# A change to a kernel

A Trainium2 kernel in raw Bass. Each change is traced through the code before it is run; then its result is given, and at the end why.

## The inputs

From the reference program:

~~~python
kernel_name = 'mk_adaln_ffn_d1_seqx_r8_032b1b'
_drawn_inputs = setup_inputs
def setup_inputs(seed: int=0):
    np.random.seed(seed)
    _w = jnp.asarray
    def _rec_inputs():
        import jax
        import jax.numpy as jnp
        _rk = jax.random.key(seed)
        x = -8.015e-05 + 0.9999 * jax.random.normal(jax.random.fold_in(_rk, 1), (64, 32, 256), jnp.float32)
        _lenS = 32 - jax.random.randint(jax.random.fold_in(_rk, 7), (64,), 0, max(1, 32 // 4) + 1, jnp.int32)
        _lenS2 = 32 - jax.random.randint(jax.random.fold_in(_rk, 8), (64,), 0, max(1, 32 // 4) + 1, jnp.int32)
        cond_1024 = 0.00191187 + 0.999416 * jax.random.normal(jax.random.fold_in(_rk, 11), (64, 128), jnp.float32)
        return (x, cond_1024)
    x, cond_1024 = _rec_inputs()
    def _L0_cond_setup():
        import jax, jax.numpy as jnp
        import numpy as np
        B, N, V_DIM, Q_DIM = (32, 100, 256, 128)
        key = jax.random.key(seed)
        k1, k2, k3, k4 = jax.random.split(key, 4)
        v = jax.random.normal(k1, (B, N, V_DIM), dtype=jnp.float32)
        q = jax.random.normal(k2, (B, Q_DIM), dtype=jnp.float32)
        W3 = jax.random.normal(k3, (Q_DIM, V_DIM), dtype=jnp.float32) * (1.0 / np.sqrt(Q_DIM))
        b3 = jnp.zeros((V_DIM,), dtype=jnp.float32)
        W2 = jax.random.normal(k4, (V_DIM, V_DIM), dtype=jnp.float32) * (1.0 / np.sqrt(V_DIM))
        b2 = jnp.zeros((V_DIM,), dtype=jnp.float32)
        return {'v': v, 'q': q, 'W3': W3, 'b3': b3, 'W2': W2, 'b2': b2}
    _L0_cond_all = _L0_cond_setup()
    _L0_cond_in = {k: v for k, v in _L0_cond_all.items() if k in ('W3', 'b3', 'W2', 'b2')}
    del _L0_cond_all
    def _L0_ffn_setup():
        import jax, jax.numpy as jnp
        import numpy as np
        from jax import lax
        H = 256
        I = 176
        E = 16
        TOP_K = 6
        IS = 2 * I
        def _swiglu(x, w13_, w2_):
            gu = x @ w13_.T
            g, u = jnp.split(gu, 2, axis=-1)
            return jax.nn.silu(g) * u @ w2_.T
        key = jax.random.key(seed)
        ks = jax.random.split(key, 6)
        return {'hidden_states': jax.random.normal(ks[0], (1, 256, H), jnp.float32), 'gate_w': jax.random.normal(ks[1], (E, H), jnp.float32) * 0.02, 'w13': jax.random.normal(ks[2], (E, 2 * I, H), jnp.float32) * 0.02, 'w2': jax.random.normal(ks[3], (E, H, I), jnp.float32) * 0.02, 'sw13': jax.random.normal(ks[4], (2 * IS, H), jnp.float32) * 0.02, 'sw2': jax.random.normal(ks[5], (H, IS), jnp.float32) * 0.02}
    _L0_ffn_all = _L0_ffn_setup()
    _L0_ffn_in = {k: v for k, v in _L0_ffn_all.items() if k in ('gate_w', 'w13', 'w2', 'sw13', 'sw2')}
    del _L0_ffn_all
    return {'x': x, 'cond_1024': cond_1024, 'L0_cond_W3': _L0_cond_in['W3'], 'L0_cond_b3': _L0_cond_in['b3'], 'L0_cond_W2': _L0_cond_in['W2'], 'L0_cond_b2': _L0_cond_in['b2'], 'L0_ffn_gate_w': _L0_ffn_in['gate_w'], 'L0_ffn_w13': _L0_ffn_in['w13'], 'L0_ffn_w2': _L0_ffn_in['w2'], 'L0_ffn_sw13': _L0_ffn_in['sw13'], 'L0_ffn_sw2': _L0_ffn_in['sw2']}
def setup_inputs(seed=0):
    import zlib
    import numpy as np
    out = dict(_drawn_inputs(seed))
    spreads = {'L0_cond_b3': (0.0, 0.1), 'L0_cond_b2': (0.0, 0.8)}
    factors = {}
    for name, (base, spread) in spreads.items():
        noise = np.random.default_rng([zlib.crc32(name.encode()), seed]).standard_normal(out[name].shape)
        drawn = base * np.exp(spread * noise) if base else spread * noise
        out[name] = jnp.asarray(drawn.astype(out[name].dtype))
    for name, factor in factors.items():
        out[name] = (out[name] * factor).astype(out[name].dtype)
    return out
~~~

## The kernel

This version passes the check below. Parts that the changes do not touch are left out, as marked.

~~~python
from contextlib import ExitStack
import concourse.bass as bass
from concourse import mybir
from concourse.alu_op_type import AluOpType as ALU
P = 128
F32 = mybir.dt.float32
F32R = mybir.dt.float32r
BF16 = mybir.dt.bfloat16
F16 = mybir.dt.float16
I32 = mybir.dt.int32
U32 = mybir.dt.uint32
ACT = mybir.ActivationFunctionType
AX = mybir.AxisListType
RING = 4
LAG = 6
AHEAD = 3
def reuse(eng, sem, value):
    if not (isinstance(value, int) and value <= 0):
        eng.wait_ge(sem, value)
def adaln_moe_ffn(nc, x_rows, xT, qT, w3, b3, w2c, b2, gateT, w13T, w2T, sw13T, sw2T,
                  ident, tri, ones, iota_e, iota_h, iota_p, token1, out, top_k):
    T, H = x_rows.shape
    KC = H // P
    B = qT.shape[1]
    N = T // B
    E = gateT.shape[2]
    I2 = w13T.shape[3]
    I = I2 // 2
    IC = I // KC
    SJ = sw2T.shape[1]
    GT = 512
    NG = T // GT
    BG = GT // N
    TG = GT // P
    TT = T // P
    TK = TT * top_k
# ... lines 37 to 47 stand in the diff
            return ctx.enter_context(nc.sbuf_tensor(name, shape, dt))
        def sem(name):
            return ctx.enter_context(nc.semaphore(name))
        w13_hi = sb("w13_hi", [P, E, KC, I2], F32R)
        w13_lo = sb("w13_lo", [P, E, KC, I2], F32R)
        w2_hi = sb("w2_hi", [IC, E, KC, H], F32R)
# ... lines 54 to 60 stand in the diff
        sil, hid_e = sil_h[:, 0:2], sil_h[:, 2:4]
        a_hi = sb("a_hi", [IC, 2, KC * P], F32R)
        a_lo = sb("a_lo", [IC, 2, KC * P], F32R)
        y_sb = sb("y_sb", [P, RING, H])
        gidx = sb("gather_index", [P, RING], U32)
        sidx = sb("scatter_index", [P, RING], U32)
# ... lines 67 to 80 stand in the diff
        sel = carve(SEL)
        OH = HALF * P // 2
        OH2 = HALF * NT
        lo1 = [sel[:, b * (OH + OH2):][:, 0:OH].bitcast(F16).rearrange("p (m n) -> p m n", m=HALF) for b in range(2)]
        hi1 = [sel[:, b * (OH + OH2) + OH:][:, 0:OH2].bitcast(F16).rearrange("p (m v n) -> p m v n", m=HALF, v=2)
               for b in range(2)]
        early = [carve(KC * GT) for _ in range(EARLY)]
# ... lines 88 to 100 stand in the diff
        shifted = r_words(0, TE).rearrange("p (t e) -> p t e", e=E)
        expd = r_words(TE, TE).rearrange("p (t e) -> p t e", e=E)
        score = r_words(2 * TE, TE).rearrange("p (t e) -> p t e", e=E)
        slot_te = r_words(0, TE).rearrange("p (t e) -> p t e", e=E)
        top = r_words(3 * TE, TT * 8).rearrange("p (t k) -> p t k", k=8)
        topi = r_words(3 * TE + TT * 8, TT * 8).bitcast(U32).rearrange("p (t k) -> p t k", k=8)
        w_tok = sb("w_tok", [P, TT, top_k])
# ... lines 108 to 114 stand in the diff
        esm = sb("esm", [P, 6, E])
        esi = sb("esi", [P, 2, E], I32)
        te_p = sb("te_p", [P, 1])
        te = sb("te", [1, NT + 2 * RING], I32)
        idx_f = r_words(TE, 2 * NT).rearrange("p (v n) -> p v n", v=2)
        idx_t = r_words(2 * TE, 2 * NT).rearrange("p (v n) -> p v n", v=2)
# ... lines 121 to 126 stand in the diff
        iota_e_sb = sb("iota_e_sb", [P, E])
        iota_h_sb = sb("iota_h_sb", [P, P], F16)
        iota_p_sb = sb("iota_p_sb", [P, 1])
        token1_sb = sb("token1_sb", [P, TT])
        q_sb = sb("q_sb", [P, B])
        w3_sb = sil_h[:, 0:2].rearrange("p a n -> p (a n)")[:, 0:H]
        vsum = sil_h[:, 2:4].rearrange("p a n -> p (a n)")[:, 0:2 * KC * BG].rearrange("p (b k n) -> p b k n", b=2, k=KC)
        qemb = sb("qemb", [P, KC, B])
        b3_sb = sb("b3_sb", [P, KC])
# ... lines 136 to 142 stand in the diff
        ps_h, ps_y = [h_y[:, 0], h_y[:, 1]], [h_y[:, 2], h_y[:, 3]]
        ps_rank, ps_logit, ps_idx = ps_h[0], ps_h[1], ps_h[1]
        s_q = sem("q_loaded")
        s_c1 = sem("w2c_gate_loaded")
        s_c2 = sem("constants_loaded")
        s_sw = sem("shared_weights_loaded")
        s_xin = [sem(f"x_group_loaded{g}") for g in range(NG)]
        s_raw = [sem(f"raw_weights_loaded{i}") for i in range(RAWN)]
# ... lines 151 to 155 left out
        s_cond = sem("cond_in_psum")
        s_hid = sem("hid_ready")
        s_gate = sem("logits_in_psum")
        s_tr = sem("hid_transposed")
        s_row = sem("hid_rows_ready")
        s_rowst = sem("hid_rows_stored")
        s_late = sem("late_hid_stored")
        s_v = sem("vector_step")
# ... lines 164 to 171 left out
        s_idxps = sem("indices_in_psum")
        s_idx = sem("indices_ready")
        s_zero = sem("zeros_set")
        s_sgu = sem("shared_gate_up_in_psum")
# ... lines 176 to 182 stand in the diff
        s_xgin = [sem(f"x_gathered{i}") for i in range(RING)]
        s_t1 = sem("x_transposed")
        s_xhi = sem("x_hi_ready")
        s_xlo = sem("x_lo_ready")
        s_gu = sem("gate_up_in_psum")
        s_sil = sem("silu_ready")
        s_h = sem("h_ready")
        s_t2 = sem("h_transposed")
        s_ahi = sem("a_hi_ready")
        s_alo = sem("a_lo_ready")
        s_yps = sem("y_in_psum")
        s_yout = sem("y_ready")
# ... lines 195 to 204 stand in the diff
            for q in rounds[:1]:
                args = (begin(q),) if begin else ()
                for r in range(RING):
                    body(q * RING + r, r, q, *args)
            with eng.Fori(1, NT // RING) as q:
# ... lines 210 to 212 left out
            for q in rounds[NT // RING:]:
# ... lines 214 to 216 left out
        def live(t):
            return not isinstance(t, int) or 0 <= t < NT
        PIECES = [(e, part, k) for e in range(E) for part in range(2) for k in range(KC)]
        def raw_piece(n):
            e, part, k = PIECES[n]
            r = n % RAWN
            return raw[:, r, 0:I2] if part == 0 else raw[0:IC, r, 0:H]
        def split_piece(w13, w2, n):
            e, part, k = PIECES[n]
            return w13[:, e, k] if part == 0 else w2[:, e, k]
        @block.sync
        def _(sp):
            sp.dma_start(q_sb[:, :], qT).then_inc(s_q, 16)
            sp.dma_start(w3_sb, w3).then_inc(s_q, 16)
            sp.dma_start(b3_sb[:, :], b3).then_inc(s_q, 16)
            sp.dma_start(x_g[0], xT[:, :, 0:GT]).then_inc(s_xin[0], 16)
            sp.dma_start(w2c_sb, w2c).then_inc(s_c1, 16)
# ... lines 234 to 312 stand in the diff
                    pool.sem_inc(s_carry, 1)
                    nc.gpsimd.indirect_dma_start(
                        out=xg[:, r, :], out_offset=None, in_=hid_dram,
                        in_offset=bass.IndirectOffsetOnAxis(ap=gidx[:, r:r + 1], axis=0),
                        bounds_check=T - 1, oob_is_err=True).then_inc(s_xgin[r], 16)
# ... lines 318 to 331 stand in the diff
                step(s, s % RING, s // RING)
            for r in range(RING):
                pool.wait_ge(s_scat[r], 16 * (NT // RING))
        def shared_act(n):
            return (act_f if n < EARLY * SJ else act_l)[:, n % 2]
        SHIFTED = 3 * NG + 2
        @block.scalar
        def _(act):
            split = [0]
            def split_hi(count):
                for _ in range(count):
                    n = split[0]
                    if n < len(PIECES):
                        act.wait_ge(s_raw[n % RAWN], 16 * (n // RAWN + 1))
                        nc.scalar.activation(split_piece(w13_hi, w2_hi, n), raw_piece(n), ACT.Copy).then_inc(s_whi, 1)
                        split[0] += 1
# ... lines 348 to 350 left out
            last.then_inc(s_qemb, 1)
            def to_rows(g):
                if g:
                    act.wait_ge(s_rowst, 16 * g)
# ... lines 355 to 371 stand in the diff
                nc.scalar.activation(shared_act(n), gu_x[:, 2 * (n % 2)], ACT.Silu).then_inc(s_ssil, 1)
            act.wait_ge(s_v, SHIFTED)
            nc.scalar.activation(expd, shifted, ACT.Exp).then_inc(s_exp, 1)
            split_hi(4)
            for n in range(EARLY * SJ):
                shared_silu(n)
                split_hi(6)
            split_hi(len(PIECES))
            def step(s, r, q):
# ... lines 381 to 383 left out
                if live(s - 1):
                    act.wait_ge(s_gu, s + 1)
                    nc.scalar.activation(sil[:, (r - 1) % 2], ps_gu[(r - 1) % 2][:, 0:I], ACT.Silu).then_inc(s_sil, 1)
# ... lines 387 to 389 left out
            act.sem_inc(s_sil, 1)
            act.sem_inc(s_ahi, 2)
            steps(act, step, NT + 3)
            for n in range(EARLY * SJ, NG * SJ):
                shared_silu(n)
        @block.vector
        def _(dve):
            count = [0]
            def chain(ins):
                count[0] += 1
                ins.then_inc(s_v, 1)
                dve.wait_ge(s_v, count[0])
            nc.vector.memset(zeros_h[:, :], 0.0)
            nc.vector.memset(te[:, :], 0).then_inc(s_zero, 1)
# ... lines 404 to 410 stand in the diff
                        x4[:, k], x4[:, k], float(N), vsum[:, g % 2, k, :].unsqueeze(2).to_broadcast([P, BG, N]),
                        ALU.mult, ALU.add)
                chain(last)
                if g == 0:
                    dve.wait_ge(s_qemb, 1)
                for k in range(KC):
                    last = nc.vector.tensor_tensor(
                        x4[:, k], x4[:, k],
                        qemb[:, k, g * BG:(g + 1) * BG].unsqueeze(2).to_broadcast([P, BG, N]), ALU.mult)
                last.then_inc(s_z, 1)
                count[0] += 1
                nc.vector.sem_inc(s_v, 1)
            def per_tile(a):
                return a.unsqueeze(2).to_broadcast([P, TT, E])
            rmax, esum, rec = (rsmall[:, n, :] for n in range(3))
            lg = ps_logit[:, 0:TE].rearrange("p (t e) -> p t e", e=E)
            dve.wait_ge(s_gate, NG)
            dve.wait_ge(s_rowst, 16 * NG)
            dve.wait_ge(s_c2, 16 * 7)
            chain(nc.vector.tensor_reduce(rmax, lg, AX.X, ALU.max))
            chain(nc.vector.tensor_tensor(shifted, lg, per_tile(rmax), ALU.subtract))
            assert count[0] == SHIFTED
            dve.wait_ge(s_exp, 1)
            chain(nc.vector.tensor_reduce(esum, expd, AX.X, ALU.add))
            chain(nc.vector.reciprocal(rec, esum))
            chain(nc.vector.tensor_tensor(score, expd, per_tile(rec), ALU.mult))
            for t in range(TT):
                last = nc.vector.max(top[:, t], score[:, t])
            chain(last)
            for t in range(TT):
                last = nc.vector.max_index(topi[:, t], top[:, t], score[:, t])
            chain(last)
            chain(nc.vector.tensor_copy(eidx[:, :].rearrange("p (t k) -> p t k", k=top_k), topi[:, :, 0:top_k]))
            sel_v = sel.rearrange("p (j e) -> p j e", e=E)
            chain(nc.vector.tensor_tensor(sel_v, eidx[:, :].unsqueeze(2).to_broadcast([P, TK, E]),
                                          iota_e_sb[:, :].unsqueeze(1).to_broadcast([P, TK, E]), ALU.is_equal))
            sel4 = sel.rearrange("p (t k e) -> p t k e", k=top_k, e=E)
            with nc.allow_low_precision("a mask of zeros and ones"):
                nc.vector.tensor_reduce(mask[:, 0:TT, :], sel.rearrange("p (t k e) -> p t e k", k=top_k, e=E),
                                        AX.X, ALU.add).then_inc(s_mask, 1)
            chain(nc.vector.tensor_reduce(esum, top[:, :, 0:top_k], AX.X, ALU.add))
            chain(nc.vector.tensor_scalar_add(rmax, esum, 1e-20))
# ... lines 453 to 468 stand in the diff
            chain(nc.vector.tensor_scalar(esi[:, 0, :], ps_rank[:, TE:TE + E], float(P - 1), None, ALU.add))
            chain(nc.vector.tensor_scalar(esi[:, 1, :], esi[:, 0, :], 7, None, ALU.arith_shift_right))
            nc.vector.memset(zero, 0.0)
            chain(nc.vector.tensor_copy(tiles, esi[:, 1, :]))
            chain(nc.vector.tensor_tensor_scan(ends, tiles, zero, 0.0, ALU.add, ALU.add))
            chain(nc.vector.tensor_tensor(begin, ends, tiles, ALU.subtract))
            chain(nc.vector.tensor_scalar(begin, begin, float(P), None, ALU.mult))
            chain(nc.vector.tensor_tensor(slot_te, ps_rank[:, 0:TE].rearrange("p (t e) -> p t e", e=E),
                                          begin.unsqueeze(1).to_broadcast([P, TT, E]), ALU.add))
            chain(nc.vector.tensor_scalar(le, ends, iota_p_sb[:, 0:1], None, ALU.is_le))
            chain(nc.vector.tensor_reduce(te_p[:, :], le, AX.X, ALU.add))
            nc.vector.tensor_scalar_min(te_p[:, :], te_p[:, :], float(E - 1)).then_inc(s_tep, 1)
            for k in range(top_k):
# ... lines 482 to 487 stand in the diff
            chain(nc.vector.tensor_scalar(slot_i[:, 1, :], slot_i[:, 0, :], 7, None, ALU.arith_shift_right))
            chain(nc.vector.tensor_copy(slot_hi[:, :], slot_i[:, 1, :]))
            chain(nc.vector.memset(hi1[0][:, 0, 1, :], 0.0))
            dve.wait_ge(s_teps, 1)
            nc.vector.tensor_copy(te[:, 3:3 + NT], ps_rank[0:1, 0:NT]).then_inc(s_te, 1)
            shared_mul(1)
            def one_hots(t):
                for half in range(2):
                    reuse(dve, s_idxmm, 2 * t + half - 1)
                    for m in range(HALF):
                        k = half * HALF + m
                        j = t * top_k + k
                        col = slice(j, j + 1) if isinstance(t, int) else bass.ds(j, 1)
                        tok = slice(t, t + 1) if isinstance(t, int) else bass.ds(t, 1)
                        last = nc.vector.tensor_scalar(hi1[half][:, m, 0, :], iota_h_sb[:, 0:NT], slot_hi[:, col],
                                                       token1_sb[:, tok], ALU.is_equal, ALU.mult)
                        if k:
                            last = nc.vector.tensor_scalar(hi1[half][:, m, 1, :], iota_h_sb[:, 0:NT], slot_hi[:, col],
                                                           float(k), ALU.is_equal, ALU.mult)
                        last = nc.vector.tensor_scalar(lo1[half][:, m, :], iota_h_sb[:, :], slot_lo[:, col],
                                                       None, ALU.is_equal)
                    last.then_inc(s_oh, 1)
            one_hots(0)
            with dve.Fori(1, TG) as t:
                one_hots(t)
            shared_mul(2)
            for g in range(1, NG):
                with dve.Fori(g * TG, (g + 1) * TG) as t:
                    one_hots(t)
# ... lines 517 to 532 stand in the diff
            dve.wait_ge(s_late, 16 * (NG - EARLY))
            for s in range(AHEAD):
                gather_index(s, s)
# ... lines 536 to 545 stand in the diff
                    gather_index(s + AHEAD, (r + AHEAD) % RING)
# ... lines 547 to 553 stand in the diff
                                            ALU.subtract).then_inc(s_alo, 1)
                if live(s - 3):
                    rt = (r - 3) % RING
                    reuse(dve, s_scat[rt], 16 * (q + (r - 3) // RING))
                    t = s - 3
                    col = slice(t, t + 1) if isinstance(t, int) else bass.ds(t, 1)
                    nc.vector.tensor_copy(sidx[:, rt:rt + 1], s_all[:, col])
                    dve.wait_ge(s_yps, s + 1)
                    nc.vector.tensor_copy(y_sb[:, rt], ps_y[rt % 2][:, 0:H]).then_inc(s_yout, 1)
            dve.sem_inc(s_xlo, 1)
            dve.sem_inc(s_h, 2)
            dve.sem_inc(s_alo, 3)
            dve.sem_inc(s_yout, LAG)
            for s in range(2 * RING):
                step(s, s % RING, s // RING)
            with dve.Fori(2, NT // RING - 1) as q:
                for r in range(RING):
# ... lines 571 to 607 stand in the diff
            for k in range(KC):
                last = nc.tensor.matmul(ps_h[0][:, k * B:(k + 1) * B], w3_sb[:, k * P:(k + 1) * P], q_sb[:, :],
                                        start=True, stop=True)
            last.then_inc(s_qps, 1)
            pe.wait_ge(s_c1, 16 * 3)
            pe.wait_ge(s_c2, 16 * 7)
            def transpose(dst, src):
                return nc.tensor.matmul(dst, src, ident_sb[:, :], is_transpose=True, start=True, stop=True)
            def logits_and_rows(g):
                pe.wait_ge(s_hid, (g + 1) * KC)
                for i in range(TG):
                    c = (g * TG + i) * E
                    for k in range(KC):
                        last = nc.tensor.matmul(ps_logit[:, c:c + E], hid[g][:, k, i * P:(i + 1) * P], gate_sb[:, k],
                                                start=(k == 0), stop=(k == KC - 1))
                last.then_inc(s_gate, 1)
                for i in range(TG):
                    reuse(pe, s_row, g * TG + i - 1)
                    for k in range(KC):
                        last = transpose(ps_x[i % 2][:, k * P:(k + 1) * P], hid[g][:, k, i * P:(i + 1) * P])
                    last.then_inc(s_tr, 1)
            for g in range(NG):
                pe.wait_ge(s_z, g + 1)
                reuse(pe, s_hid, (g - 1) * KC)
# ... lines 632 to 638 stand in the diff
                    logits_and_rows(g - 1)
            logits_and_rows(NG - 1)
            def shared_gu(n):
                g, j = n // SJ, n % SJ
                h = hid[g] if g < EARLY else hid_l[g - EARLY]
                if n == 0:
                    pe.wait_ge(s_sw, 32)
                    pe.wait_ge(s_row, NG * TG)
                reuse(pe, s_smul, n - 1)
# ... lines 648 to 651 left out
                last.then_inc(s_sgu, 1)
            def shared_down(n):
                g, j = n // SJ, n % SJ
                pe.wait_ge(s_smul, n + 1)
                if g and g < EARLY:
                    pe.wait_ge(s_base, 2 * g)
                for i in range(TG):
                    bank = h_y[:, (2 if g < EARLY else 2 * (g - EARLY)) + i // 2]
                    last = nc.tensor.matmul(bank[:, (i % 2) * H:(i % 2 + 1) * H],
                                            shared_act(n)[:, i * P:(i + 1) * P], sw2[:, j],
                                            start=(j == 0 and i % 2 == 0), stop=(j == SJ - 1), skip_group_check=True)
                last.then_inc(s_sdown, 1)
            def place(t):
                for half in range(2):
                    pe.wait_ge(s_oh, 2 * t + (half + 1))
                    for m in range(HALF):
                        last = nc.tensor.matmul(ps_idx[:, 0:2 * NT], lo1[half][:, m], hi1[half][:, m],
# ... lines 669 to 675 stand in the diff
            pe.wait_ge(s_zero, 2)
            nc.tensor.matmul(ps_rank[:, 0:TE + E], tri_sb[:, :], mask[:, :, :], start=True, stop=False)
            for t in range(TT):
                n = TT - t
                last = nc.tensor.matmul(ps_rank[:, (t + 1) * E:TE + E], ones_sb[:, :],
                                        mask[:, t, :].unsqueeze(1).to_broadcast([P, n, E]),
                                        start=False, stop=(t == TT - 1))
# ... lines 683 to 686 left out
            nc.tensor.matmul(ps_rank[0:1, 0:P], te_p[:, :], ident_sb[:, :], start=True, stop=True).then_inc(s_teps, 1)
            zero_pass(True)
            place(0)
            with pe.Fori(1, TG) as t:
# ... lines 691 to 693 left out
            for g in range(1, NG):
                with pe.Fori(g * TG, (g + 1) * TG) as t:
                    place(t)
                if g + 2 < EARLY * SJ:
# ... lines 698 to 700 left out
            for n in range(NG + 2, EARLY * SJ):
                shared_gu(n)
                shared_down(n - 1)
            shared_down(EARLY * SJ - 1)
            pe.wait_ge(s_te, 1)
            pe.wait_ge(s_wlo, len(PIECES))
            pe.wait_ge(s_base, 2 * EARLY)
            pe.wait_ge(s_smul, EARLY * SJ)
            def experts(q):
                at = slice(q * RING, (q + 2) * RING) if isinstance(q, int) else bass.ds(q * RING, 2 * RING)
                return nc.values_load_multi_w_load_instructions(
                    te[0:1, at], engines=(mybir.EngineType.PE,), min_val=0, max_val=E - 1,
                    skip_runtime_bounds_check_because="te is a count of experts, cut to E - 1")[1]
            def step(s, r, q, tile_expert):
                if live(s):
                    pe.wait_ge(s_xgin[r], 16 * q + 16)
                    for k in range(KC):
                        last = transpose(ps_x[r % 2][:, k * P:(k + 1) * P], xg[:, r, k * P:(k + 1) * P])
# ... lines 719 to 730 left out
                if live(s - 2):
                    b = r % 2
                    pe.wait_ge(s_h, s + 1)
# ... lines 734 to 747 left out
            pe.sem_inc(s_gu, 1)
            pe.sem_inc(s_t2, 2)
            pe.sem_inc(s_yps, 3)
            steps(pe, step, NT + 3, experts)
            pe.wait_ge(s_hl, 16 * (NG - EARLY))
            pe.wait_ge(s_yout, LAG + NT)
# ... lines 754 to 759 left out
def kernel(**inputs):
# ... lines 761 to 766 left out
    B, N, H = x.shape
    T, KC = B * N, H // P
    w13, w2, sw13, sw2 = (a["L0_ffn_" + n] for n in ("w13", "w2", "sw13", "sw2"))
    E, I2 = w13.shape[:2]
    I = I2 // 2
    IS = sw13.shape[0] // 2
    SJ = -(-IS // P)
    TT = T // P
# ... lines 775 to 781 left out
    ins = {
# ... lines 783 to 797 left out
        "iota_e": np.tile(ar(E, dtype=np.float32), (P, 1)),
        "iota_h": np.tile(ar(P).astype(np.float16), (P, 1)),
# ... lines 800 to 802 left out
    ins = {k: np.ascontiguousarray(v) for k, v in ins.items()}
# ... lines 804 to 806 left out
    adaln_moe_ffn(nc, top_k=6, **aps)
    r = run_bass_kernel_spmd(nc, [ins], core_ids=[0])
    return r.results[0][_OUT].reshape(B, N, H)
~~~

## The check

Each version is built for the chip and then run in the instruction-level simulator with its race detector on. The run must end, and the outputs must be finite and agree with the reference within bounds. A version can fail by a data race, a semaphore race, a deadlock, NaN or inf, wrong values, a read of memory that it has not written, or a refusal by the build. The simulator fills memory that was never written with NaN and refuses most reads of bytes that still belong to an earlier tile. The race detector takes semaphore waits and drains, with what follows from them, as order. Queue order serves between TensorE's matmuls and transposes, except in the row-tile case below; on another engine it does not order a compute instruction's write after an earlier compute instruction's read, whatever the distance. It also counts as data races, when nothing orders them, two engines on one PSUM bank and 32-partition quadrant, reads included; two matmuls from different row tiles of one tiling mode into one bank and quadrant; and two Pool instructions in which different Q7 cores both read or both write the same 16 partitions, the cores being counted from each operand's start partition. A wait on an engine's compute instruction covers its earlier compute instructions. Most reads of SBUF or PSUM bytes last written under another tensor's name are refused, padding included.

## Change 1, to the kernel above

~~~diff
--- before.py
+++ after.py
@@ -37,11 +37,10 @@
     NT = -(-(TK + E - 1) // RING) * RING
     EARLY = NG // 2
     HALF = top_k // 2
-    SKIP = 1 << 15
-    assert NT <= P and top_k * T < SKIP
-    hid_dram = nc.dram_tensor("hid_rows", (T, H), F32, kind="Internal").ap()
-    y_dram = nc.dram_tensor("expert_rows", (T * top_k, H), F32, kind="Internal").ap()
-    base_dram = nc.dram_tensor("base_rows", (EARLY * GT, H), F32, kind="Internal").ap()
+    W = H + top_k
+    assert NT <= P
+    hid_dram = nc.dram_tensor("hid_rows", (T, W), F32, kind="Internal").ap()
+    sums = [nc.dram_tensor(f"sum{i}", (T + P, H), F32, kind="Internal").ap() for i in range(2)]
     late_dram = nc.dram_tensor("late_hid", (NG - EARLY, P, KC, GT), F32, kind="Internal").ap()
     with ExitStack() as ctx:
         def sb(name, shape, dt=F32):
@@ -54,7 +53,7 @@
         w2_lo = sb("w2_lo", [IC, E, KC, H], F32R)
         sw13 = sb("sw13", [P, KC, 2, SJ * P])
         sw2 = sb("sw2", [P, SJ, H])
-        xg = sb("x_gathered", [P, RING, H])
+        xg = sb("x_gathered", [P, RING, W])
         x_hi = sb("x_hi", [P, 2, KC * P], F32R)
         x_lo = sb("x_lo", [P, 2, KC * P], F32R)
         sil_h = sb("silu_and_h", [P, 4, I])
@@ -67,14 +66,16 @@
         RAWN = 4
         SEL = TK * E
         R_END = GT * KC + SEL
-        LATE = (NG - EARLY) * KC * GT
-        arena = sb("arena", [P, R_END + EARLY * KC * GT + TG * H + RAWN * I2])
+        arena = sb("arena", [P, max(R_END + EARLY * KC * GT + TG * H + RAWN * I2, (NG + 3) * TG * H)])
         at = [0]
         def carve(n, start=None):
             a = at[0] if start is None else start
             at[0] = a + n
             return arena[:, a:a + n]
         x_g = [carve(KC * GT).rearrange("p (k n) -> p k n", k=KC) for _ in range(2)]
+        LATE_X = E - -(-(NG - 2) * KC * GT // (KC * I2))
+        x_late = w13_lo[:, LATE_X:].rearrange("p e k n -> p (e k n)").bitcast(F32)
+        x_g += [x_late[:, g * KC * GT:(g + 1) * KC * GT].rearrange("p (k n) -> p k n", k=KC) for g in range(NG - 2)]
         w2c_sb = carve(KC * H).rearrange("p (k n) -> p k n", k=KC)
         assert at[0] <= R_END
         act_f = carve(2 * GT, 0).rearrange("p (b n) -> p b n", b=2)
@@ -88,13 +89,17 @@
         rows = carve(TG * H)
         raw = carve(RAWN * I2).rearrange("p (r n) -> p r n", r=RAWN)
         hid = [h.rearrange("p (k n) -> p k n", k=KC) for h in early]
-        hid += [b[:, :, :].rearrange("p r n -> p (r n)").rearrange("p (k n) -> p k n", k=KC) for b in (xg, y_sb)]
+        hid += [b[:, :, :].rearrange("p r n -> p (r n)")[:, 0:KC * GT].rearrange("p (k n) -> p k n", k=KC)
+                for b in (xg, y_sb)]
         base = [h.rearrange("p (t n) -> p t n", t=TG) for h in early]
         rows4 = rows.rearrange("p (t n) -> p t n", t=TG)
-        YT = 3
-        y_t = [carve(top_k * H, n * top_k * H).rearrange("p (k n) -> p k n", k=top_k) for n in range(YT)]
-        hid_l = [carve(KC * GT).rearrange("p (k n) -> p k n", k=KC) for _ in range(NG - EARLY)]
-        act_l = xg[:, :, :].rearrange("p r n -> p (r n)").rearrange("p (b n) -> p b n", b=2)
+        def sums_of_group(a):
+            return a.rearrange("p (t n) -> p t n", t=TG)
+        hid_l = [carve(KC * GT, g * KC * GT).rearrange("p (k n) -> p k n", k=KC) for g in range(NG - EARLY)]
+        sum_a = [sums_of_group(carve(TG * H)) for _ in range(NG - 1)]
+        sum_a.append(y_sb[:, :, :])
+        sum_b = [sums_of_group(carve(TG * H)) for _ in range(2)]
+        act_l = xg[:, :, :].rearrange("p r n -> p (r n)")[:, 0:2 * GT].rearrange("p (b n) -> p b n", b=2)
         def r_words(a, n):
             return rows[:, a:a + n]
         TE = TT * E
@@ -108,7 +113,7 @@
         rsmall = sb("rsmall", [P, 3, TT])
         eidx = sb("eidx", [P, TK])
         slot = sb("slot", [P, TK])
-        slot_i = sb("slot_i", [P, 2, TK], I32)
+        slot_i = r_words(TE, 2 * TK).bitcast(I32).rearrange("p (v n) -> p v n", v=2)
         slot_lo = sb("slot_lo", [P, TK])
         slot_hi = sb("slot_hi", [P, TK])
         mask = sb("mask", [P, TT + 1, E], BF16)
@@ -121,6 +126,10 @@
         assert 2 * NT <= TE
         g_all = sb("g_all", [P, NT], U32)
         s_all = sb("s_all", [P, NT], U32)
+        k_all = sb("k_all", [P, NT])
+        w_pick = sb("w_pick", [P, RING, top_k])
+        w_slot = sb("w_slot", [P, RING])
+        past_end = sb("past_end", [P, 1])
         ident_sb = sb("ident_sb", [P, P])
         tri_sb = sb("tri_sb", [P, P], BF16)
         ones_sb = sb("ones_sb", [P, P], BF16)
@@ -136,7 +145,8 @@
         b2_sb = sb("b2_sb", [P, KC])
         gate_sb = sb("gate_sb", [P, KC, E])
         zeros_h = sb("zeros_h", [P, P], F16)
-        odd = sil_h[:, :, :].rearrange("p a n -> p (a n)")[:, 0:2 * H].rearrange("p (b n) -> p b n", b=2)
+        assert 2 * (OH + OH2) + H <= SEL
+        zero_row = sel[:, SEL - H:]
         gu_x = ctx.enter_context(nc.psum_tensor("gu_x", [P, 4, GT], F32))
         h_y = ctx.enter_context(nc.psum_tensor("h_y", [P, 4, GT], F32))
         ps_gu, ps_x = [gu_x[:, 0], gu_x[:, 1]], [gu_x[:, 2], gu_x[:, 3]]
@@ -176,7 +186,9 @@
         s_ssil = sem("shared_silu_ready")
         s_smul = sem("shared_act_ready")
         s_sdown = sem("shared_down_done")
-        s_xt = sem("x_rows_loaded")
+        s_sum0 = sem("sums_initialised")
+        s_wst = sem("weights_stored")
+        s_w = sem("weights_ready")
         s_base = sem("base_ready")
         s_basest = sem("base_stored")
         s_gi = sem("gather_index_ready")
@@ -195,10 +207,10 @@
         s_scat = [sem(f"y_scattered{i}") for i in range(RING)]
         s_carry = sem("carries_a_wait")
         s_hl = sem("late_hid_loaded")
-        s_yt = [sem(f"expert_rows_loaded{i}") for i in range(YT)]
-        s_acc = [sem(f"sum_loaded{i}") for i in range(RING)]
-        s_done = sem("token_tile_done")
-        s_out = [sem(f"out_stored{i}") for i in range(RING)]
+        s_suma = [sem(f"sum_loaded{g}") for g in range(NG)]
+        s_add = sem("sums_added")
+        s_done = sem("late_half_done")
+        s_out = sem("out_stored")
         block = ctx.enter_context(nc.Block())
         def steps(eng, body, last, begin=None):
             rounds = range(-(-last // RING))
@@ -234,79 +246,74 @@
             sp.dma_start(b2_sb[:, :], b2).then_inc(s_c1, 16)
             sp.dma_start(x_g[1], xT[:, :, GT:2 * GT]).then_inc(s_xin[1], 16)
             sp.dma_start(gate_sb[:, :, :], gateT).then_inc(s_c1, 16)
-            for dst, src in ((ident_sb, ident), (tri_sb, tri), (ones_sb, ones), (iota_e_sb, iota_e),
-                             (iota_h_sb, iota_h), (iota_p_sb, iota_p), (token1_sb, token1)):
-                sp.dma_start(dst[:, :], src).then_inc(s_c2, 16)
+            for g in range(2, NG):
+                sp.dma_start(x_g[g], xT[:, :, g * GT:(g + 1) * GT]).then_inc(s_xin[g], 16)
             def load_raw(n):
                 if n >= RAWN:
                     sp.wait_ge(s_wlo, n - RAWN + 1)
                 e, part, k = PIECES[n]
                 sp.dma_start(raw_piece(n), (w13T if part == 0 else w2T)[e, k]).then_inc(s_raw[n % RAWN], 16)
-            n = 0
-            while n < RAWN:
+            for n in range(RAWN):
                 load_raw(n)
-                n += 1
+            for dst, src in ((ident_sb, ident), (tri_sb, tri), (ones_sb, ones), (iota_e_sb, iota_e),
+                             (iota_h_sb, iota_h), (iota_p_sb, iota_p), (token1_sb, token1)):
+                sp.dma_start(dst[:, :], src).then_inc(s_c2, 16)
+            for n in range(RAWN, 2 * RAWN):
+                load_raw(n)
             sp.dma_start(sw13[:, :, :, :], sw13T).then_inc(s_sw, 16)
             sp.dma_start(sw2[:, :, :], sw2T).then_inc(s_sw, 16)
+            for n in range(2 * RAWN, len(PIECES)):
+                load_raw(n)
+            def rows_of(dram, g):
+                return dram[g * GT:(g + 1) * GT, :].rearrange("(t p) n -> p t n", p=P)
+            sp.dma_start(sums[0][T:T + P, :], x_rows[0:P, :]).then_inc(s_sum0, 16)
+            sp.dma_start(sums[1][T:T + P, :], x_rows[0:P, :]).then_inc(s_sum0, 16)
             for g in range(NG):
-                if g + 2 < NG:
-                    sp.wait_ge(s_cond, g + 1)
-                    sp.dma_start(x_g[g % 2], xT[:, :, (g + 2) * GT:(g + 3) * GT]).then_inc(s_xin[g + 2], 16)
-                for _ in range(3 if g else 4):
-                    load_raw(n)
-                    n += 1
-                if g >= EARLY:
-                    sp.wait_ge(s_hid, (g + 1) * KC)
-                    sp.dma_start(late_dram[g - EARLY], hid[g]).then_inc(s_late, 16)
-                sp.wait_ge(s_row, (g + 1) * TG)
-                sp.dma_start(hid_dram[g * GT:(g + 1) * GT, :].rearrange("(t p) n -> p t n", p=P),
-                             rows4).then_inc(s_rowst, 16)
-            for g in range(EARLY):
-                while n < len(PIECES) * (g + 1) // EARLY:
-                    load_raw(n)
-                    n += 1
-                sp.wait_ge(s_sgu, (g + 1) * SJ)
-                sp.dma_start(base[g], x_rows[g * GT:(g + 1) * GT, :].rearrange("(t p) n -> p t n", p=P))\
-                  .then_inc(s_xt, 16)
+                sp.dma_start(sums[0][g * GT:(g + 1) * GT, :], x_rows[g * GT:(g + 1) * GT, :]).then_inc(s_sum0, 16)
+            sp.wait_ge(s_w, 1)
+            sp.dma_start(hid_dram[:, H:W].rearrange("(t p) k -> p t k", p=P), w_tok[:, :, :]).then_inc(s_wst, 16)
+            sp.wait_ge(s_zero, 3)
+            for g in range(EARLY, NG):
+                sp.dma_start(rows_of(sums[1], g), zero_row.unsqueeze(1).to_broadcast([P, TG, H])).then_inc(s_sum0, 16)
             for g in range(EARLY):
                 sp.wait_ge(s_base, (g + 1) * 2)
-                sp.dma_start(base_dram[g * GT:(g + 1) * GT, :].rearrange("(t p) n -> p t n", p=P), base[g])\
-                  .then_inc(s_basest, 16)
+                sp.dma_start(rows_of(sums[1], g), base[g]).then_inc(s_basest, 16)
             sp.wait_ge(s_basest, 16 * EARLY)
             sp.wait_ge(s_late, 16 * (NG - EARLY))
+            sp.wait_ge(s_sum0, 16 * (2 + NG + NG - EARLY))
             sp.wait_ge(s_yout, LAG + 1)
             for g in range(NG - EARLY):
                 sp.dma_start(hid_l[g], late_dram[g]).then_inc(s_hl, 16)
             for r in range(RING):
                 sp.wait_ge(s_scat[r], 16 * (NT // RING))
-            def load_y(t):
-                sp.dma_start(y_t[t % YT], y_dram[t * P * top_k:(t + 1) * P * top_k, :]
-                             .rearrange("(p k) n -> p k n", k=top_k)).then_inc(s_yt[t % YT], 16)
-            def load_acc(t):
-                src = base_dram if t < EARLY * TG else x_rows
-                sp.dma_start(y_sb[:, t % RING], src[t * P:(t + 1) * P, :]).then_inc(s_acc[t % RING], 16)
-            for t in range(YT):
-                load_y(t)
-                load_acc(t)
-            for t in range(TT):
-                if t + YT < TT:
-                    if t >= 1:
-                        sp.wait_ge(s_out[(t - 1) % RING], 16 * ((t - 1) // RING + 1))
-                    load_acc(t + YT)
-                sp.wait_ge(s_done, t + 1)
-                if t + YT < TT:
-                    load_y(t + YT)
-                sp.dma_start(out[t * P:(t + 1) * P, :], y_sb[:, t % RING]).then_inc(s_out[t % RING], 16)
-            for r in range(RING):
-                sp.wait_ge(s_out[r], 16 * (TT // RING))
+            def store_out(g):
+                sp.wait_ge(s_add, g + 1)
+                sp.dma_start(rows_of(out, g), sum_a[g]).then_inc(s_out, 16)
+            for g in range(NG):
+                if g >= 2:
+                    store_out(g - 2)
+                sp.dma_start(sum_a[g], rows_of(sums[0], g)).then_inc(s_suma[g], 16)
+                sp.dma_start(sum_b[g % 2], rows_of(sums[1], g)).then_inc(s_suma[g], 16)
+            for g in range(EARLY, NG):
+                for b in range(2):
+                    sp.wait_ge(s_done, 2 * (g - EARLY) + b + 1)
+                    at_t = g * GT + b * GT // 2
+                    sp.dma_start(out[at_t:at_t + GT // 2, :].rearrange("(t p) n -> p t n", p=P),
+                                 sum_a[g][:, 2 * b:2 * b + 2, :]).then_inc(s_out, 16)
+            sp.wait_ge(s_out, 16 * (EARLY + 2 * (NG - EARLY)))
         @block.gpsimd
         def _(pool):
             for n in range(len(PIECES)):
                 pool.wait_ge(s_whi, n + 1)
+                if PIECES[n] == (LATE_X, 0, 0):
+                    pool.wait_ge(s_cond, NG)
                 nc.gpsimd.tensor_sub(split_piece(w13_lo, w2_lo, n), raw_piece(n),
                                      split_piece(w13_hi, w2_hi, n).bitcast(F32)).then_inc(s_wlo, 1)
             pool.wait_ge(s_rowst, 16 * NG)
+            pool.wait_ge(s_wst, 16)
             pool.wait_ge(s_late, 16 * (NG - EARLY))
+            pool.wait_ge(s_sum0, 16 * (2 + NG + NG - EARLY))
+            pool.wait_ge(s_basest, 16 * EARLY)
             def step(s, r, q):
                 if live(s):
                     pool.wait_ge(s_gi, s + 1)
@@ -318,14 +325,15 @@
                 t, rt = s - LAG, (r - LAG) % RING
                 if live(t):
                     pool.wait_ge(s_yout, s + 1)
+                    reuse(pool, s_scat[(rt - 2) % RING], 16 * (q + (r - LAG - 2) // RING + 1))
                     pool.sem_inc(s_carry, 1)
                     nc.gpsimd.indirect_dma_start(
-                        out=y_dram, out_offset=bass.IndirectOffsetOnAxis(ap=sidx[:, rt:rt + 1], axis=0),
-                        in_=y_sb[:, rt, :], in_offset=None,
-                        bounds_check=T * top_k - 1, oob_is_err=False).then_inc(s_scat[rt], 16)
-            for s in range(2 * RING):
+                        out=sums[r % 2], out_offset=bass.IndirectOffsetOnAxis(ap=sidx[:, rt:rt + 1], axis=0),
+                        in_=y_sb[:, rt, :], in_offset=None, compute_op=ALU.add,
+                        bounds_check=T + P - 1, oob_is_err=True).then_inc(s_scat[rt], 16)
+            for s in range(3 * RING):
                 step(s, s % RING, s // RING)
-            with pool.Fori(2, NT // RING) as q:
+            with pool.Fori(3, NT // RING) as q:
                 for r in range(RING):
                     step(q * RING + r, r, q)
             for s in range(NT, NT + LAG):
@@ -355,17 +363,24 @@
                 for i in range(TG):
                     act.wait_ge(s_tr, g * TG + i + 1)
                     nc.scalar.activation(rows4[:, i], ps_x[i % 2][:, 0:H], ACT.Copy).then_inc(s_row, 1)
-            split_hi(2)
+                act.wait_ge(s_row, (g + 1) * TG)
+                act.dma_start(hid_dram[g * GT:(g + 1) * GT, 0:H].rearrange("(t p) n -> p t n", p=P),
+                              rows4).then_inc(s_rowst, 16)
+            split_hi(4)
             act.wait_ge(s_c1, 16 * 3)
             for g in range(NG):
                 act.wait_ge(s_cond, g + 1)
                 bank = ps_gu if g % 2 == 0 else ps_y
                 for m in range(KC):
                     nc.scalar.activation(hid[g][:, m], bank[m], ACT.Relu, bias=b2_sb[:, m:m + 1]).then_inc(s_hid, 1)
-                split_hi(3)
+                split_hi(6)
+                if g >= EARLY:
+                    act.wait_ge(s_hid, (g + 1) * KC)
+                    act.dma_start(late_dram[g - EARLY], hid[g]).then_inc(s_late, 16)
                 if g:
                     to_rows(g - 1)
             to_rows(NG - 1)
+            split_hi(8)
             def shared_silu(n):
                 act.wait_ge(s_sgu, n + 1)
                 reuse(act, s_sdown, n - 1)
@@ -404,7 +419,7 @@
             nc.vector.memset(mask[:, TT, :], 0.0).then_inc(s_zero, 1)
             for g in range(NG):
                 dve.wait_ge(s_xin[g], 16)
-                x4 = x_g[g % 2].rearrange("p k (b n) -> p k b n", n=N)
+                x4 = x_g[g].rearrange("p k (b n) -> p k b n", n=N)
                 chain(nc.vector.tensor_reduce(vsum[:, g % 2], x4, AX.X, ALU.add))
                 for k in range(KC):
                     last = nc.vector.scalar_tensor_tensor(
@@ -453,16 +468,17 @@
             chain(nc.vector.reciprocal(rec, rmax))
             chain(nc.vector.tensor_tensor(w_tok[:, :, :], top[:, :, 0:top_k],
                                           rec.unsqueeze(2).to_broadcast([P, TT, top_k]), ALU.mult))
+            nc.vector.sem_inc(s_w, 1)
             def shared_mul(n):
                 dve.wait_ge(s_ssil, n + 1)
                 a = shared_act(n)
                 nc.vector.tensor_tensor(a, a, gu_x[:, 2 * (n % 2) + 1], ALU.mult).then_inc(s_smul, 1)
-            def base_add(g):
-                dve.wait_ge(s_xt, 16 * (g + 1))
+            def base_copy(g):
+                dve.wait_ge(s_sgu, (g + 1) * SJ)
                 dve.wait_ge(s_sdown, (g + 1) * SJ)
                 for b in range(2):
                     v = base[g][:, 2 * b:2 * b + 2, :].rearrange("p t n -> p (t n)")
-                    nc.vector.tensor_tensor(v, v, ps_y[b], ALU.add).then_inc(s_base, 1)
+                    nc.vector.tensor_copy(v, ps_y[b]).then_inc(s_base, 1)
             shared_mul(0)
             tiles, ends, begin, zero, le = (esm[:, n, :] for n in range(5))
             dve.wait_ge(s_rank, 1)
@@ -482,6 +498,7 @@
                 last = nc.vector.tensor_tensor(sel4[:, :, k], sel4[:, :, k], slot_te, ALU.mult)
             chain(last)
             chain(nc.vector.tensor_reduce(slot[:, :], sel_v, AX.X, ALU.add))
+            nc.vector.memset(zero_row, 0.0).then_inc(s_zero, 1)
             chain(nc.vector.tensor_copy(slot_i[:, 0, :], slot[:, :]))
             chain(nc.vector.tensor_scalar(slot_i[:, 1, :], slot_i[:, 0, :], P - 1, None, ALU.bitwise_and))
             chain(nc.vector.tensor_copy(slot_lo[:, :], slot_i[:, 1, :]))
@@ -517,16 +534,16 @@
                 if g + 2 < EARLY * SJ:
                     shared_mul(g + 2)
                 if g == 1:
-                    base_add(0)
+                    base_copy(0)
             dve.wait_ge(s_idxps, 1)
             chain(nc.vector.tensor_copy(idx_f[:, :, :], ps_idx[:, 0:2 * NT].rearrange("p (v n) -> p v n", v=2)))
+            nc.vector.tensor_copy(k_all[:, :], idx_f[:, 1, :])
             nc.vector.tensor_scalar(g_all[:, :], idx_f[:, 0, :], -1.0, 0.0, ALU.add, ALU.max)
-            chain(nc.vector.tensor_scalar(idx_t[:, 0, :], idx_f[:, 0, :], 0.0, float(SKIP), ALU.is_equal, ALU.mult))
-            chain(nc.vector.scalar_tensor_tensor(idx_t[:, 1, :], idx_f[:, 0, :], float(top_k), idx_f[:, 1, :],
-                                                 ALU.mult, ALU.add))
-            chain(nc.vector.scalar_tensor_tensor(idx_f[:, 1, :], idx_t[:, 1, :], float(-top_k), idx_t[:, 0, :],
+            chain(nc.vector.tensor_scalar(past_end[:, :], iota_p_sb[:, 0:1], float(T + 1), None, ALU.add))
+            chain(nc.vector.tensor_scalar(idx_t[:, 0, :], idx_f[:, 0, :], 0.0, past_end[:, 0:1],
+                                          ALU.is_equal, ALU.mult))
+            chain(nc.vector.scalar_tensor_tensor(s_all[:, :], idx_f[:, 0, :], -1.0, idx_t[:, 0, :],
                                                  ALU.add, ALU.add))
-            chain(nc.vector.tensor_copy(s_all[:, :], idx_f[:, 1, :]))
             def gather_index(s, r):
                 col = slice(s, s + 1) if isinstance(s, int) else bass.ds(s, 1)
                 nc.vector.tensor_copy(gidx[:, r:r + 1], g_all[:, col]).then_inc(s_gi, 1)
@@ -536,10 +553,13 @@
             for n in range(NG + 2, EARLY * SJ):
                 shared_mul(n)
             for g in range(1, EARLY):
-                base_add(g)
+                base_copy(g)
             def step(s, r, q):
                 if live(s):
                     dve.wait_ge(s_xhi, s + 1)
+                    col = slice(s, s + 1) if isinstance(s, int) else bass.ds(s, 1)
+                    nc.vector.scalar_tensor_tensor(w_pick[:, r], iota_e_sb[:, 0:top_k], k_all[:, col], xg[:, r, H:W],
+                                                   ALU.is_equal, ALU.mult, accum_out=w_slot[:, r:r + 1])
                     nc.vector.tensor_tensor(x_lo[:, r % 2], ps_x[r % 2][:, 0:KC * P], x_hi[:, r % 2].bitcast(F32),
                                             ALU.subtract).then_inc(s_xlo, 1)
                 if not isinstance(s, int) or s + AHEAD < NT:
@@ -547,7 +567,8 @@
                 if live(s - 1):
                     b = (r - 1) % 2
                     dve.wait_ge(s_sil, s + 1)
-                    nc.vector.tensor_tensor(hid_e[:, b], sil[:, b], ps_gu[b][:, I:I2], ALU.mult).then_inc(s_h, 1)
+                    nc.vector.scalar_tensor_tensor(hid_e[:, b], sil[:, b], w_slot[:, (r - 1) % RING:(r - 1) % RING + 1], ps_gu[b][:, I:I2],
+                                                   ALU.mult, ALU.mult).then_inc(s_h, 1)
                 if live(s - 2):
                     dve.wait_ge(s_ahi, s + 1)
                     nc.vector.tensor_tensor(a_lo[:, r % 2], ps_h[r % 2][0:IC, 0:KC * P], a_hi[:, r % 2].bitcast(F32),
@@ -571,37 +592,21 @@
                     step(q * RING + r, r, q)
             for s in range(NT - RING, NT + 3):
                 step(s, s % RING, s // RING)
-            n = EARLY * SJ
-            seq = [0]
-            for t in range(TT):
-                if n < NG * SJ:
+            def add_sums(g):
+                dve.wait_ge(s_suma[g], 32)
+                nc.vector.tensor_tensor(sum_a[g], sum_a[g], sum_b[g % 2], ALU.add).then_inc(s_add, 1)
+            for i in range(NG - EARLY):
+                for j in range(SJ):
+                    n = (EARLY + i) * SJ + j
                     shared_mul(n)
-                    n += 1
-                acc, part = y_sb[:, t % RING], odd[:, t % 2]
-                y = y_t[t % YT]
-                dve.wait_ge(s_yt[t % YT], 16 * (t // YT + 1))
-                dve.wait_ge(s_acc[t % RING], 16 * (t // RING + 1))
-                late = t >= EARLY * TG
-                if late:
-                    dve.wait_ge(s_sdown, (t // TG + 1) * SJ)
-                    i = t - EARLY * TG
-                for k in range(top_k):
-                    if k >= 2:
-                        dve.wait_ge(s_v, count[0] - 1)
-                    if k == 1:
-                        if late:
-                            ins = nc.vector.scalar_tensor_tensor(
-                                part, y[:, k], w_tok[:, t, k:k + 1],
-                                h_y[:, i // 2, (i % 2) * H:(i % 2 + 1) * H], ALU.mult, ALU.add)
-                        else:
-                            ins = nc.vector.tensor_scalar(part, y[:, k], w_tok[:, t, k:k + 1], None, ALU.mult)
-                    else:
-                        dst = part if k % 2 else acc
-                        ins = nc.vector.scalar_tensor_tensor(dst, y[:, k], w_tok[:, t, k:k + 1], dst, ALU.mult, ALU.add)
-                    ins.then_inc(s_v, 1)
-                    count[0] += 1
-                dve.wait_ge(s_v, count[0])
-                nc.vector.tensor_tensor(acc, acc, part, ALU.add).then_inc(s_done, 1)
+                    if n - EARLY * SJ < NG:
+                        add_sums(n - EARLY * SJ)
+                dve.wait_ge(s_sdown, (EARLY + i + 1) * SJ)
+                for b in range(2):
+                    v = sum_a[EARLY + i][:, 2 * b:2 * b + 2, :].rearrange("p t n -> p (t n)")
+                    if b == 0:
+                        dve.wait_ge(s_add, EARLY + i + 1)
+                    nc.vector.tensor_tensor(v, v, h_y[:, 2 * i + b], ALU.add).then_inc(s_done, 1)
         @block.tensor
         def _(pe):
             pe.wait_ge(s_q, 16 * 3)
@@ -632,7 +637,7 @@
                 bank = ps_gu if g % 2 == 0 else ps_y
                 for m in range(KC):
                     for k in range(KC):
-                        last = nc.tensor.matmul(bank[m], w2c_sb[:, k, m * P:(m + 1) * P], x_g[g % 2][:, k],
+                        last = nc.tensor.matmul(bank[m], w2c_sb[:, k, m * P:(m + 1) * P], x_g[g][:, k],
                                                 start=(k == 0), stop=(k == KC - 1))
                 last.then_inc(s_cond, 1)
                 if g:
@@ -669,7 +674,7 @@
                                                 start=False, stop=False, skip_group_check=True)
                     last.then_inc(s_idxmm, 1)
             def zero_pass(start):
-                return nc.tensor.matmul(ps_idx[:, 0:2 * NT], zeros_h[:, :], iota_h_sb[:, 0:1].to_broadcast([P, 2 * NT]),
+                return nc.tensor.matmul(ps_idx[:, 0:2 * NT], zeros_h[:, 0:P], iota_h_sb[:, 0:1].to_broadcast([P, 2 * NT]),
                                         start=start, stop=not start, skip_group_check=True)
             shared_gu(0)
             pe.wait_ge(s_mask, 1)
~~~

### Trace

1. The diff in order.
   - DRAM: `hid_dram` is widened to W = 262; `sums[0..1]` of (T+P, H) replace `y_dram` and `base_dram`.
   - SBUF: `xg` has W-wide slots. `arena` is 7168 words. `x_g[2..3]` lie in `w13_lo[:, 13:]`. `hid_l`, `sum_a` and `sum_b` are carved. `slot_i` moves into `rows`. New names are `k_all`, `w_pick`, `w_slot`, `past_end` and `zero_row`.
   - Semaphores: `s_sum0`, `s_wst`, `s_w`, `s_suma`, `s_add`, `s_out`.
   - SP: new load order, sum initialisation, final loads and stores.
   - Pool: `s_cond` wait, new start waits, accumulating scatter.
   - ACT: issues the row and late stores; split counts change.
   - DVE: `base_copy`, index arithmetic, weight pick, scaled h, final adds.
   - PE: `x_g[g]`.

2. Sizes: T=2048, H=256, KC=2, E=16, I2=352, SJ=3, NG=4, EARLY=2, TK=96, NT=112. Does SBUF fit? The printed tensors sum to about 220,556 bytes, against about 220,152 before. Growth is xg 96, arena 512, k_all 448, w_pick 96, w_slot 16 and past_end 4, less slot_i 768: 404 bytes. Both totals exceed 208 KiB, the approximate usable figure in the Trainium skill's SBUF page. The old kernel nevertheless builds, so the scratch is smaller here; against 224 KiB (229,376) about 8.8 KB remains. The exact limit is not printed. The risk is small.

3. Arena overlaps. `hid_l` is 0..2047, `sum_a[0..2]` 2048..5119, `sum_b` 5120..7167, which ends exactly at 7168. Earlier users are x_g[0..1] 0..2047, w2c_sb 2048..2559, act_f 0..1023, sel 1024..2559, early 2560..4607, rows 4608..5631 and raw 5632..7039. `hid_l` is loaded after `s_yout >= LAG + 1`, so PE has passed placement and the early shared work. The sums are loaded after all four `s_scat[r] >= 448`, and `s_basest` was waited for. No live bytes are hit.

4. `zero_row` is sel words 1280..1535. OH=192 and OH2=336, so the one-hots end at 1056. Its memset follows `chain(...tensor_reduce(slot...))`, the last reader of `sel_v`. `s_zero` takes its third increment there and SP waits for 3; PE's wait for 2 follows te and mask in queue order. `slot_i` occupies rows 256..447, once `expd`; the score chain has finished reading that, and `idx_f` is written only after the chained copy to `slot_hi`.

5. Late x in `w13_lo`: LATE_X = 16 - ceil(2048/704) = 13, so 2112 words hold 2048. Pool stops before piece 52 with `pool.wait_ge(s_cond, NG)`, hence after the last conditioning matmul and the DVE updates before it. Could that hang? ACT has split 4+6+6+6=22 pieces before it needs the fourth `s_cond`, far below 52. Pieces 52..63 rewrite all 2112 words under the same tensor. No cycle.

6. SP now blocks on raw loads up to `s_wlo >= 60`. Does anything earlier need SP's later DMAs? The row and late stores moved to ACT, and `base_copy` waits only on `s_sgu` and `s_sdown`. Constants and shared weights need at most `s_wlo` 4. ACT reaches 36 splits, then 40 after exp, then +6 per shared silu, so 64 at the fourth. Those silus need PE and DVE, not SP beyond raw pieces. The queue drains.

7. ACT stores. `to_rows` waits `s_row >= (g+1)*TG` before its DMA; the next group waits `s_rowst >= 16*g` before overwriting `rows4`. Late stores share `s_late`, but every waiter asks for the full 32. The w_tok store touches columns 256..261 only, and DVE waited `s_rowst` 64 before `s_w`, so it is ordered anyway.

8. Pool start: `s_sum0` must reach 128; SP issues 2 tails, 4 x groups and 2 zero groups, eight DMAs. `s_basest` 32 covers the other rows of `sums[1]`. All rows are initialised, including T..T+127.

9. Scatter. The Trainium skill's DMA page warns that an accumulating DMA loses writes if another access of the bytes lands between, and that a repeated index in one DMA loses additions. Order: t=0 (q=1, r=2) gives 16*0, skipped; t=2 (q=2, r=0) waits slot 0 at 16*(2-2+1)=16, which is tile 0; t=6 (q=3, r=0) waits slot 0 at 32, tile 4. Tile t uses `sums[t % 2]` since LAG is even. The chain t-2 before t holds through t=111. Indices: padding gives -1 + (p + 2049) = 2048 + p, unique and at most 2175, the bound; a real tile holds one expert, and a token picks it once. Accumulation is issued from Pool, which that page allows.

10. Scatter deadlock: DVE step s waits for scatter s-7, issued in Pool step s-1; Pool step s needs `s_yout` for tile s-6 from DVE step s-3. No loop.

11. Weight pick. DVE reads `xg[:, r, H:W]` after `s_xhi >= s + 1`, hence after the gather. The next gather of that slot follows `gather_index` at a later DVE step, so its wait on `s_gi` covers the read. `act_l` overlaps the weight columns of slots 0..2; ACT has passed PE's transposes of h that follow `s_h`, so those reads are done.

12. `w_slot` is written in step s and read as a pointer scalar in step s+1 on the same engine, the stale read the VectorE page warns about. The following `x_lo` increments `s_xlo`; gate-up uses x_lo, then `s_gu`, then `s_sil`, for which DVE waits immediately before the read. PE's own wait on `s_xlo` is in omitted lines, though those were correct and unchanged. Rewriting at s+4 follows `s_ahi` at s+2, downstream of that read. The value is (iota==k)*w accumulated; addition as the accumulator's reduction is assumed, for no printed line states it. `hid_e` has one PSUM input, legal.

13. Finish. `store_out(g-2)` precedes reuse of `sum_b[g%2]`. DVE does add_sums 0,1,2 in i=0, then waits `s_sdown` 9 and `s_add` 3; i=1 adds 3 and waits 12 and 4. SP loads group 2 after `s_add` 1 and group 3 after 2, both reachable. Banks h_y 0,1 are read before PE fills 2,3 for group 3. `s_out` totals 2+4=6, matching 96. `sum_a[3]` is `y_sb`, free after the scatters.

14. Arithmetic: x plus weighted experts plus shared output, early from `sums[1]`, late from PSUM; scaling h before w2 is linear. No fault was found. The riskiest new access is the accumulating scatter, closed by `reuse(pool, s_scat[(rt - 2) % RING], ...)`; residual doubt lies in `accum_out` and space. Forecast: a pass.

Verdict before the run: it passes the check (chance of passing: 80 in 100).

### Result

The version passed the check.

## Why change 1 passed

A near version failed with a data race:

~~~text
RaceCondition: Single-core race (core 0)
WRITE(w_slot) without proper synchronization with prior op READ(w_slot) which is DVE instruction #391, but this WRITE is only synchronized with DVE instructions through #386.
[cut]
~~~

From that version to this one:

~~~diff
--- before.py
+++ after.py
@@ -128,6 +128,6 @@
         s_all = sb("s_all", [P, NT], U32)
         k_all = sb("k_all", [P, NT])
-        w_pick = sb("w_pick", [P, 2, top_k])
-        w_slot = sb("w_slot", [P, 2])
+        w_pick = sb("w_pick", [P, RING, top_k])
+        w_slot = sb("w_slot", [P, RING])
         past_end = sb("past_end", [P, 1])
         ident_sb = sb("ident_sb", [P, P])
@@ -559,6 +559,6 @@
                     dve.wait_ge(s_xhi, s + 1)
                     col = slice(s, s + 1) if isinstance(s, int) else bass.ds(s, 1)
-                    nc.vector.scalar_tensor_tensor(w_pick[:, r % 2], iota_e_sb[:, 0:top_k], k_all[:, col], xg[:, r, H:W],
-                                                   ALU.is_equal, ALU.mult, accum_out=w_slot[:, r % 2:r % 2 + 1])
+                    nc.vector.scalar_tensor_tensor(w_pick[:, r], iota_e_sb[:, 0:top_k], k_all[:, col], xg[:, r, H:W],
+                                                   ALU.is_equal, ALU.mult, accum_out=w_slot[:, r:r + 1])
                     nc.vector.tensor_tensor(x_lo[:, r % 2], ps_x[r % 2][:, 0:KC * P], x_hi[:, r % 2].bitcast(F32),
                                             ALU.subtract).then_inc(s_xlo, 1)
@@ -568,5 +568,5 @@
                     b = (r - 1) % 2
                     dve.wait_ge(s_sil, s + 1)
-                    nc.vector.scalar_tensor_tensor(hid_e[:, b], sil[:, b], w_slot[:, b:b + 1], ps_gu[b][:, I:I2],
+                    nc.vector.scalar_tensor_tensor(hid_e[:, b], sil[:, b], w_slot[:, (r - 1) % RING:(r - 1) % RING + 1], ps_gu[b][:, I:I2],
                                                    ALU.mult, ALU.mult).then_inc(s_h, 1)
                 if live(s - 2):
~~~

The easiest place to break is the reuse of the per-tile weight `w_slot`. DVE writes it for tile s in step s and reads it as a scalar of the scaled product in step s+1.

In the near version the slot was `r % 2`, so step s+2 wrote it again. The waits between are `s_ahi` in step s+1, which vouches only for tile s-1, `s_scat` and `s_yps` in that step, which stand for still older tiles, and `dve.wait_ge(s_xhi, s + 1)`, which follows the x path and not the product. The message says just that: `WRITE(w_slot)` is covered through DVE instruction #386, while the read is #391. That this is the pair of tile s+2's pick and tile s's product is likely; the ids are not printed beside the code.

With `w_slot[:, r:r + 1]` and RING 4 the rewrite comes in step s+4. Step s+2 has by then waited `s_ahi` to s+3. Its two preset increments make that tile s's `a_hi`, made from the transposed h, which needs `s_h` from the product that read the slot.

The deciding rule is the check's: queue order on DVE does not order a write after an earlier read.

The trace in hindsight. The forecast was right. Step 12 decided it: "Rewriting at s+4 follows `s_ahi` at s+2" is the chain that the near version lacked. Recounted and holding: 404 bytes of growth, 7168 arena words, LATE_X 13, eight `s_sum0` DMAs, the scatter waits 0, 16 and 32, and `s_out` 96.

Step 12 leaned on an unprinted PE wait for `s_xlo` and on a guess that `accum_out` adds; step 2 lacked the exact space limit. The result settles that the build finds space and that the simulator's accumulation gives the right weight. How a chip would act is not run.

To carry over. When a pipelined DVE step gains a small per-tile scalar written in one step and read in the next, count its slots: before each rewrite, a wait DVE has already made must follow from the instruction that last read that slot, or DVE must have made an explicit drain since that read.
